# A change to a kernel

A Trainium2 kernel in raw Bass. Each change is traced through the code before it is run; then its result is given, and at the end why.

## The inputs

From the reference program:

~~~python
kernel_name = 'mk_flamingo_gated_d2_seqx_r8_786ae6'
~~~

The reference program's inputs, by name, type and shape:

~~~text
x: float32 [16, 56, 128]
ctx_1024: float32 [16, 1500, 128]
mask_BxS2_ff1: float32 [16, 1500]
mask_BxS2_if1: int32 [16, 1500]
g_xattn: float32 [2]
g_ffn: float32 [2]
L0_xattn_wq: float32 [128, 128]
L0_xattn_wk: float32 [128, 128]
L0_xattn_wv: float32 [128, 128]
L0_xattn_ln_gamma: float32 [128]
L0_xattn_ln_beta: float32 [128]
L0_xattn_dense_w: float32 [128, 128]
L0_xattn_dense_b: float32 [128]
L0_ffn_w_gate: float32 [512, 128]
L0_ffn_w_up: float32 [512, 128]
L0_ffn_w_down: float32 [128, 512]
L1_xattn_W_q: float32 [128, 128]
L1_xattn_b_q: float32 [128]
L1_xattn_W_k: float32 [128, 128]
L1_xattn_b_k: float32 [128]
L1_xattn_W_v: float32 [128, 128]
L1_xattn_b_v: float32 [128]
L1_xattn_W_o: float32 [128, 128]
L1_xattn_b_o: float32 [128]
L1_ffn_gate_w: float32 [8, 128]
L1_ffn_w1: float32 [512, 8, 128]
L1_ffn_b1: float32 [8, 512]
L1_ffn_w2: float32 [128, 8, 512]
L1_ffn_b2: float32 [8, 128]
~~~

## The kernel

This version passes the check below. Parts that the changes do not touch are left out, as marked.

~~~python
from contextlib import ExitStack
import concourse.bass as bass
from concourse import mybir
ALU = mybir.AluOpType
ACT = mybir.ActivationFunctionType
AX = mybir.AxisListType
F32 = mybir.dt.float32
BF16 = mybir.dt.bfloat16
I32 = mybir.dt.int32
B, S, D = 16, 56, 128
S2 = 1500
H, DK = 16, 8
T, TK = 12, 125
GT, NG = 4, 3
NT = B // 2
HALF = 64
COLS = NT * 128
INNER = 512
FC = INNER // 128
E = 8
HQ = H * S
HQ2 = HQ // 2
CH = HQ // 128
KC = 3
KCW = S2 // KC
PAIRW = 2 * S
PW = 32
NPAIR = H // 2
SLOTS = 2 * NG
KVW = D + H
# ... lines 31 to 56 stand in the diff
        sems = {}
        def sem(name):
            if name not in sems:
                sems[name] = ctx.enter_context(nc.semaphore(name))
            return sems[name]
# ... lines 62 to 64 left out
        att = sb("att", [128, NT, D])
        xT = sb("xT", [128, COLS])
        qT = sb("qT", [128, COLS])
# ... lines 68 to 71 left out
        ident = sb("ident", [128, 128])
# ... lines 73 to 86 stand in the diff
        wkv_mean = sb("wkv_mean", [128, 2])
        wq0_sb = sb("wq0_sb", [128, D])
        dense_sb = sb("dense_sb", [128, D])
        bq_sb = sb("bq_sb", [128, 1])
        bk_sb = sb("bk_sb", [128, 1])
        wq1_sb = sb("wq1_sb", [128, D])
        wk1_sb = sb("wk1_sb", [128, D])
        wv1_sb = sb("wv1_sb", [128, D])
        wo1_sb = sb("wo1_sb", [128, 4, D])
# ... lines 96 to 98 left out
        mi = sb("mi", [128, B * T], I32)
# ... lines 100 to 104 left out
        cT = [sb(f"cT{n}", [128, S2]) for n in range(2)]
        kvall = sb("kvall", [128, B, KVW])
# ... lines 107 to 111 left out
        arena = sb("arena", [128, 8240])
        KN = arena[:, 0:3072].rearrange("p (s t d) -> p s t d", s=6, t=GT)
        VN = arena[:, 3072:6192].rearrange("p (s t d) -> p s t d", s=6, t=GT)
        SQ = arena[:, 6192:8240].rearrange("p (s n) -> p s n", s=2)
        hid = arena[:, 0:4096].rearrange("p (t n) -> p t n", t=NT)
# ... lines 117 to 133 stand in the diff
        wdnb = sb("wdnb", [128, FC, D], BF16)
# ... lines 135 to 137 left out
        xqb = sb("xqb", [128, NT, D], BF16)
        xqT = sb("xqT", [128, COLS], BF16)
        amax = sb("amax", [128, NT])
        qs = sb("qs", [128, NT])
        cg = sb("cg", [128, NT])
# ... lines 143 to 153 stand in the diff
        pg = sb("pg", [128, NT, E])
# ... lines 155 to 157 left out
        ps = ctx.enter_context(nc.psum_tensor("ps", [128, 8, 512], F32))
# ... lines 159 to 163 left out
        def bc(ap, n, shape):
            return ap.unsqueeze(n).broadcast_to(shape)
        @block.sync
        def _(sp):
# ... lines 168 to 175 left out
            def load_ctx0(b, par, wait):
                if wait:
                    sp.wait_ge(sem("y_ready"), NG * (b - 1))
                sp.dma_start(cT[par][:], ctxT[:, bass.ds(b * S2, S2)]).then_inc(sem(f"ctx0_in{par}"), 16)
            def pair0(i):
                for par in range(2):
                    load_ctx0(2 * i + par, par, not (isinstance(i, int) and i == 0))
            pair0(0)
# ... lines 184 to 193 stand in the diff
                sp.dma_start(mixed[b].rearrange("(h s) e -> s h e", h=H),
                             att[r:r + S, b // 2, :].rearrange("s (h e) -> s h e", h=H)).then_inc(sem("mix_out"), 16)
            sp.wait_ge(sem("mix_out"), 16 * B)
            for par in range(2):
# ... lines 198 to 222 stand in the diff
            sp.wait_ge(sem("moe_done"), 2 * E)
            for par in range(2):
# ... lines 225 to 231 stand in the diff
                for t in range(NT):
                    ins = nc.tensor.transpose(bank4(bank)[:, t, :], src[:, t, :], ident[:])
# ... lines 234 to 263 left out
                ins.then_inc(sem("y_ready"), 1)
# ... lines 265 to 279 left out
            def pair(i):
                first = isinstance(i, int) and i == 0
                last = isinstance(i, int) and i == B // 2 - 1
# ... lines 283 to 285 left out
                for g in range(NG):
                    if not last:
# ... lines 288 to 300 stand in the diff
            project_tiles(xT, dense_sb[:], 6, "dense_ps")
# ... lines 302 to 335 left out
            pe.wait_ge(sem("xT1_ready"), 1)
# ... lines 337 to 397 stand in the diff
                n = b * T + t
                pe.wait_ge(sem("p_ready"), n + 1)
                if t == 0 and not first:
                    pe.wait_ge(sem("o_ready"), b - 1)
                for p in range(NPAIR):
                    r, c = PW * (p % 4), PAIRW * (p // 4)
                    ins = nc.tensor.matmul(ps[r:r + PW, 6 + par, c:c + PAIRW], Vp[par][0:TK, t, p, :],
# ... lines 405 to 443 stand in the diff
            for t in range(NT):
# ... lines 445 to 447 left out
            def up(e, par, first):
                pe.wait_ge(sem(f"w1_in{par}"), loads(e, par))
# ... lines 450 to 490 left out
        def _(act):
# ... lines 492 to 494 left out
            act.wait_ge(sem("setup_done"), 1)
# ... lines 496 to 505 left out
                act.wait_ge(sem("y_ready"), n + 1)
# ... lines 507 to 514 left out
            def values(n, k):
                act.wait_ge(sem("kn_ready"), n + 1)
                act.wait_ge(sem("kv_done"), n + 1)
                for t in range(GT):
                    c0 = 1024 * (k % NG) + 256 * t + D
# ... lines 520 to 522 left out
            def pair(i):
                first = isinstance(i, int) and i == 0
                for par in range(2):
                    for g in range(NG):
# ... lines 527 to 530 left out
                            values(n - 1, (k - 1) % SLOTS)
# ... lines 532 to 537 stand in the diff
            ln_std(4, eps_ln)
            act.wait_ge(sem("xqT_ps"), 1)
            nc.scalar.copy(xqT[:], ps[:, 4, :].bitcast(BF16)).then_inc(sem("xqT_ready"), 1)
# ... lines 541 to 547 left out
            for t in range(NT):
                act.wait_ge(sem("hqT_ps"), t + 1)
                nc.scalar.copy(hqT[:, t, :, :].rearrange("p c n -> p (c n)"),
                               ps[:, 4 + t % 2, :].bitcast(BF16)[:, 0:INNER]).then_inc(sem("hqT_ready"), 1)
            ln_std(5, eps_ln)
            act.wait_ge(sem("xT1_ps"), 1)
# ... lines 554 to 567 stand in the diff
                if not (first and t < 2):
                    act.wait_ge(sem("pv_done"), n - 1)
                act.wait_ge(sem("kb_ready"), 1)
                src = ps[0:TK, 2 * (t % 2):2 * (t % 2) + 2, 0:HQ2]
# ... lines 572 to 587 stand in the diff
            act.wait_ge(sem("logit_ready"), 1)
            nc.scalar.activation(pr[:], pr[:], ACT.Exp).then_inc(sem("pexp_ready"), 1)
            def inner(e, par, first_pair):
                act.wait_ge(sem(f"b1_in{par}"), loads(e, par))
                if first_pair and par == 0:
                    act.wait_ge(sem("pads_ready"), 1)
                for u in range(8):
# ... lines 595 to 598 left out
                    dst = hT[:, par, c, 512 * k:512 * k + 512].rearrange("p (b q) -> p b q", q=HALF)[:, :, 0:S]
# ... lines 600 to 607 left out
        def _(pool):
            def keys(b, par, g, first):
# ... lines 610 to 616 left out
                nc.gpsimd.tensor_tensor(kn, kn, bc(row[0:TK, GAMMA, :], 1, [TK, GT, D]),
                                        ALU.mult).then_inc(sem("kg_ready"), 1)
                pool.wait_ge(sem("kg_ready"), n + 1)
                nc.gpsimd.tensor_tensor(kn, kn, bc(row[0:TK, BETA, :], 1, [TK, GT, D]),
                                        ALU.add).then_inc(sem("kb0_ready"), 1)
            def pair(i):
                for par in range(2):
# ... lines 624 to 646 stand in the diff
            steps = [0]
            def step(ins):
                steps[0] += 1
                ins.then_inc(sem("dve_step"), 1)
                dve.wait_ge(sem("dve_step"), steps[0])
# ... lines 652 to 674 left out
            step(v.memset(att[:], 0.0))
# ... lines 676 to 686 stand in the diff
            dve.wait_ge(sem("wkv_in"), 16)
# ... lines 688 to 762 left out
            for t in range(NT):
                ins = v.tensor_tensor(att[:, t, :].rearrange("p (h d) -> p h d", h=H),
# ... lines 765 to 770 stand in the diff
                            apply_absolute_value=True).then_inc(sem("wabs_ready"), 1)
# ... lines 772 to 816 left out
            for t in range(NT):
                dve.wait_ge(sem("silu_ready"), t + 1)
                v.scalar_tensor_tensor(hid[:, t, :], ps[:, 2 + t % 2, :], cu[:, t:t + 1], silu[:, t % 2, :],
                                       ALU.mult, ALU.mult).then_inc(sem("hid_ready"), 1)
# ... lines 821 to 825 left out
            for t in range(NT):
                ins = v.scalar_tensor_tensor(x[:, t, :], bank4(6)[:, t, :], cd[:, t:t + 1], x[:, t, :],
# ... lines 828 to 904 stand in the diff
            v.memset(hT[:, :, :, :].rearrange("p s c (b q) -> p (s c b) q", q=HALF)[:, :, S:HALF],
# ... lines 906 to 910 left out
            v.tensor_tensor(pr[:], lg, bc(pm[:], 2, full3), ALU.subtract).then_inc(sem("logit_ready"), 1)
# ... lines 912 to 948 left out
def _layout(v):
# ... lines 950 to 957 left out
    wo = np.zeros((4, PW, 2, 2, D), f)
# ... lines 959 to 964 stand in the diff
    sel = np.zeros((128, 128), f)
# ... lines 966 to 968 left out
    return {
# ... lines 970 to 972 left out
# ... lines 973 to 989 stand in the diff
        "w1": v["L1_ffn_w1"].transpose(2, 1, 0).reshape(D, E * INNER),
        "b1": v["L1_ffn_b1"].reshape(E * FC, 128).T,
        "w2": v["L1_ffn_w2"].transpose(1, 2, 0).reshape(E, FC, 128, D).transpose(2, 0, 1, 3).reshape(128, E * INNER),
# ... lines 993 to 998 stand in the diff
# ... lines 999 to 1010 left out
~~~

## The check

Each version is built for the chip and then run in the instruction-level simulator with its race detector on. The run must end, and the outputs must be finite and agree with the reference within bounds. A version can fail by a data race, a semaphore race, a deadlock, NaN or inf, wrong values, a read of memory that it has not written, or a refusal by the build. The simulator fills memory that was never written with NaN and refuses most reads of bytes that still belong to an earlier tile.

## Change 1, to the kernel above

~~~diff
--- before.py
+++ after.py
@@ -31,26 +31,50 @@
 EPS_LN, EPS_IN = 1e-5, 1e-6
 ROUND = 12582912.0
 SCALE = 1.0 / float(DK) ** 0.5
+KEY_PART = (0, 0, 0, 1, 1, 2)
+QUERY_PART = (0, 1, 2, 0, 1, 0)
+STACK = len(KEY_PART)
+ROWS = 2 * DK
+ONES = STACK * ROWS
+KSW = NPAIR * S2 + 128 - TK
 MXS = [f"MX{n}" for n in range(CH * KC)]
-PREP = ["K0", "K1", "K2", "V0", "V1", "V2"] + MXS + ["SH"]
-FULL = ["K0", "K1", "K2", "DEN", "V0", "V1", "V2", "WO"] + MXS + ["SH"]
-def aux_at(w, unit, full):
-    if not full:
-        return (0 if isinstance(w, int) and w < 0 else len(PREP)) + PREP.index(unit)
-    if isinstance(w, int) and w >= B - 1:
-        return 2 * len(PREP) + len(FULL) * (B - 2) + 2 * (w - (B - 1)) + ["DEN", "WO"].index(unit)
-    return w * len(FULL) + (2 * len(PREP) - len(FULL)) + FULL.index(unit)
-def prepared(b):
-    return len(PREP) if isinstance(b, int) and b == 0 else len(FULL) * b + (2 * len(PREP) - len(FULL))
-def loads(b, par):
-    return 8 * b + (16 - 8 * par)
+PLACES = [["V0", "MX0", "MX1"], ["V1", "MX2", "DEN"], ["V2", "MX3", "MX4"], ["WO", "MX5", "MX6"],
+          ["K0", "MX7", "MX8"], ["K1", "MX9", "MX10"], ["K2", "MX11", "MX12"], ["MX13", "MX14", "MX15"],
+          ["MX16", "MX17", None], ["MX18", "MX19", None], ["MX20", None, None], ["SH", None, None]]
+FULL = [u for places in PLACES for u in places if u]
+EARLY = ["K0", "K1", "K2", "K0'", "K1'", "K2'", "V0", "V1", "V2"]
+PREP = EARLY + MXS + ["SH"]
+SECOND = [u for u in FULL if u not in ("DEN", "WO")]
+NEXT_LAST = [u for u in FULL if u[0] != "K"]
+ENDS = ["DEN", "WO"]
+def units(w):
+    if not isinstance(w, int):
+        return FULL
+    return PREP if w < 0 else SECOND if w == 0 else ENDS if w >= B - 1 else NEXT_LAST if w == B - 2 else FULL
+def aux_start(w):
+    if isinstance(w, int):
+        return 0, sum(len(units(k)) for k in range(-1, w))
+    return len(FULL), len(PREP) + len(SECOND) - len(FULL)
+def aux_at(w, unit):
+    m, c = aux_start(w)
+    c += units(w).index(unit)
+    return c if m == 0 else w * m + c
+def bank_of(w, unit):
+    return (aux_start(w)[1] + units(w).index(unit)) % 2
+def emptied(w, unit):
+    m, c = aux_start(w)
+    c += units(w).index(unit)
+    return c // 2 + 1 if m == 0 else w * (m // 2) + (c // 2 + 1)
+def loads(b, par, n=1):
+    return 8 * n * b + (16 - 8 * par) * n
 def in_pairs(eng, body, pairs):
     body(0)
     with eng.Fori(1, pairs - 1) as i:
         body(i)
     body(pairs - 1)
 def build(nc, xh, ctxT, m0, m1, gates, rows, bq, bk, wkv0, wq0, dense0, wg0, wu0, wd0, wq1, wk1, wv1, wo1,
-          gatew, w1, b1, w2, b2, ident_in, hmask_in, den_sel_in, rank_in, out):
+          gatew, w1, b1, w2, b2, bv, ident_in, hmask_in, hmask1_in, pmask_in,
+          den_sel_in, rank_in, out):
     with ExitStack() as ctx:
         def sb(name, shape, dt=F32):
             return ctx.enter_context(nc.sbuf_tensor(name, shape, dt))
@@ -73,14 +97,17 @@
         identb = sb("identb", [128, 128], BF16)
         onesf = sb("onesf", [128, 128])
         hmask = sb("hmask", [128, H])
+        hmask1 = sb("hmask1", [128, H])
+        pmask = sb("pmask", [128, 2])
+        bv_sb = sb("bv_sb", [128, 2])
         den_sel = sb("den_sel", [128, 128])
         rank = sb("rank", [128, NT, E])
         eps_ln = sb("eps_ln", [128, 1])
         eps_in = sb("eps_in", [128, 1])
         gate_sb = sb("gate_sb", [128, 4])
         th = sb("th", [128, 4])
-        row = sb("row", [128, 5, D])
-        GAMMA, BETA, DENSE_B, B_V, B_O = range(5)
+        row = sb("row", [128, 4, D])
+        GAMMA, BETA, DENSE_B, B_O = range(4)
         gmask = sb("gmask", [128, D])
         bmask = sb("bmask", [128, D])
         wkv = sb("wkv", [128, 2, D])
@@ -117,17 +144,6 @@
         hqb = arena[:, 4096:6144].bitcast(BF16).rearrange("p (t n) -> p t n", t=NT)
         hqT = arena[:, 6144:8192].bitcast(BF16).rearrange("p (t c n) -> p t c n", t=NT, c=FC)
         hT = arena[:, 0:8192].rearrange("p (s c n) -> p s c n", s=2, c=FC)
-        KT = [[sb(f"KT{n}_{k}", [128, S2]) for k in range(2)] for n in range(2)]
-        QH = [[sb(f"QH{n}_{k}", [128, H // 2, S]) for k in range(2)] for n in range(2)]
-        Kb = [sb(f"Kb{n}", [128, S2], BF16) for n in range(2)]
-        Qb = [sb(f"Qb{n}", [128, H, S], BF16) for n in range(2)]
-        Vp = [sb(f"Vp{n}", [128, T, NPAIR, PW]) for n in range(2)]
-        P = [sb(f"P{n}", [128, HQ]) for n in range(2)]
-        mx = sb("mx", [128, CH, KC])
-        mneg = sb("mneg", [128, CH], BF16)
-        O = sb("O", [128, 2 * PAIRW])
-        rden = sb("rden", [128, 2 * PAIRW])
-        On = sb("On", [128, 2 * PAIRW])
         wgu = sb("wgu", [128, 2, INNER])
         wdn = sb("wdn", [128, FC, D])
         wgub = sb("wgub", [128, 2, INNER], BF16)
@@ -143,11 +159,25 @@
         cu = sb("cu", [128, NT])
         cd = sb("cd", [128, NT])
         silu = sb("silu", [128, 2, INNER])
+        KP = [[sb(f"KP{n}_{k}", [128, S2], BF16) for k in range(3)] for n in range(2)]
+        krest = kvall[:, :, :].rearrange("p b n -> p (b n)")[:, 0:S2]
+        QP = [wgub[:].rearrange("p k n -> p (k n)"), xqb[:].rearrange("p t d -> p (t d)"), xqT[:]]
+        QD = [[sb(f"QD{n}_{k}", [128, 2, S], BF16) for k in range(3)] for n in range(2)]
+        KS = [sb("KS0", [128, KSW], BF16)[:], arena[:, 0:KSW // 2 + 1].bitcast(BF16)[:, 0:KSW]]
+        QS = [sb(f"QS{n}", [128, HQ], BF16) for n in range(2)]
+        Qb = [sb(f"Qb{n}", [128, H, S], BF16) for n in range(2)]
+        Vp = [sb(f"Vp{n}", [128, T, NPAIR, PW]) for n in range(2)]
+        P = [sb(f"P{n}", [128, HQ]) for n in range(2)]
+        mx = sb("mx", [128, CH, KC])
+        mneg = sb("mneg", [128, CH], BF16)
+        O = sb("O", [128, 2 * PAIRW])
+        rden = sb("rden", [128, 2 * PAIRW])
+        On = sb("On", [128, 2 * PAIRW])
         gw_sb = sb("gw_sb", [128, E])
         b1_sb = [sb(f"b1_{n}", [128, FC]) for n in range(2)]
         b2_sb = sb("b2_sb", [64, NT, D])
-        w1_sb = [sb(f"w1_{n}", [128, INNER]) for n in range(2)]
-        w2_sb = [sb(f"w2_{n}", [128, FC, D]) for n in range(2)]
+        w1_sb = [wgu[:, n, :] for n in range(2)]
+        w2_sb = [silu[:, n, :].rearrange("p (c d) -> p c d", c=FC) for n in range(2)]
         pr = sb("pr", [128, NT, E])
         pc = sb("pc", [128, NT, E])
         ph = sb("ph", [128, NT, E])
@@ -184,10 +214,14 @@
             with sp.Fori(1, B // 2) as i:
                 pair0(i)
             for dst, src in ((dense_sb[:], dense0), (wgu[:, 0, :], wg0), (wgu[:, 1, :], wu0), (wdn[:], wd0),
-                             (mi[0:TK, :], m1), (bq_sb[:], bq), (bk_sb[:], bk), (wq1_sb[:], wq1), (wk1_sb[:], wk1),
+                             (mi[0:TK, :], m1), (hmask1[:], hmask1_in), (pmask[:], pmask_in),
+                             (bv_sb[:], bv), (bq_sb[:], bq), (bk_sb[:], bk), (wq1_sb[:], wq1), (wk1_sb[:], wk1),
                              (wv1_sb[:], wv1), (wo1_sb[:], wo1), (den_sel[:], den_sel_in), (rank[:], rank_in),
                              (gw_sb[:], gatew), (b2_sb[:], b2)):
                 sp.dma_start(dst, src).then_inc(sem("late_in"), 16)
+            for par in range(2):
+                sp.wait_ge(sem("y_ready"), NG * (B - 1 + par))
+                sp.dma_start(cT[par][:], ctxT[:, S2 * par:S2 * par + S2]).then_inc(sem(f"ctx1_in{par}"), 16)
             sp.wait_ge(sem("att0_ready"), 1)
             for b in range(B):
                 r = HALF * (b % 2)
@@ -198,25 +232,40 @@
                 sp.dma_start(att[HALF * par:HALF * par + S, :, :],
                              mixed.rearrange("(i two) (s j) e -> two s i (j e)", two=2, s=S)[par]
                              ).then_inc(sem("mix_in"), 16)
+            def load_ctx1(w, par):
+                sp.wait_ge(sem("aux_ready"), aux_at(w - 1, "V2") + 1)
+                sp.dma_start(cT[par][:], ctxT[:, bass.ds((w + 2) * S2, S2)]).then_inc(sem(f"ctx1_in{par}"), 16)
+            def stack(b, par, first_pair):
+                if not first_pair:
+                    sp.wait_ge(sem("sc_ready"), T * (b - 1))
+                sp.wait_ge(sem("kp3_ready"), b + 1)
+                for j, part in enumerate(KEY_PART):
+                    sp.dma_start(KS[par][ROWS * j:ROWS * j + ROWS, 0:NPAIR * S2].rearrange("r (p n) -> r p n", p=NPAIR),
+                                 KP[par][part][:]).then_inc(sem(f"stacked{par}"), 16)
+                sp.wait_ge(sem("q_ready"), b + 1)
+                for j, part in enumerate(QUERY_PART):
+                    sp.dma_start(QS[par][ROWS * j:ROWS * j + ROWS, :].rearrange("r (p n) -> r p n", p=NPAIR),
+                                 QD[par][part][:].rearrange("p k s -> p (k s)")).then_inc(sem(f"stacked{par}"), 16)
             def pair1(i):
+                fixed = isinstance(i, int)
                 for par in range(2):
-                    b = 2 * i + par
-                    if isinstance(i, int) and i == 0:
-                        sp.wait_ge(sem("y_ready"), NG * (B - 1 + par))
-                    else:
-                        sp.wait_ge(sem("aux_free"), len(FULL) * (b - 2) + len(PREP))
-                    sp.dma_start(cT[par][:], ctxT[:, bass.ds(b * S2, S2)]).then_inc(sem(f"ctx1_in{par}"), 16)
-            pair1(0)
-            with sp.Fori(1, B // 2) as i:
-                pair1(i)
+                    w = 2 * i + par
+                    if not (fixed and w + 2 >= B):
+                        load_ctx1(w, par)
+                    if not (fixed and w == B - 1):
+                        if fixed and w == 0:
+                            sp.wait_ge(sem("ks1_ready"), 1)
+                        stack(w + 1, 1 - par, fixed and w == 0)
+            stack(0, 0, True)
+            in_pairs(sp, pair1, B // 2)
             def experts(i):
                 for par in range(2):
                     e = 2 * i + par
                     if not (isinstance(i, int) and i == 0):
                         sp.wait_ge(sem("down_ready"), 2 * (e - 1))
-                    sp.dma_start(w1_sb[par][:], w1[:, bass.ds(e * INNER, INNER)]).then_inc(sem(f"w1_in{par}"), 16)
+                    sp.dma_start(w1_sb[par], w1[:, bass.ds(e * INNER, INNER)]).then_inc(sem(f"w1_in{par}"), 16)
                     sp.dma_start(b1_sb[par][:], b1[:, bass.ds(e * FC, FC)]).then_inc(sem(f"b1_in{par}"), 16)
-                    sp.dma_start(w2_sb[par][:], w2[:, bass.ds(e * INNER, INNER)]).then_inc(sem(f"w2_in{par}"), 16)
+                    sp.dma_start(w2_sb[par], w2[:, bass.ds(e * INNER, INNER)]).then_inc(sem(f"w2_in{par}"), 16)
             experts(0)
             with sp.Fori(1, E // 2) as i:
                 experts(i)
@@ -225,7 +274,7 @@
                 sp.dma_start(out.rearrange("(i two) s d -> two s i d", two=2)[par],
                              x[HALF * par:HALF * par + S, :, :]).then_inc(sem("out_done"), 16)
             sp.wait_ge(sem("out_done"), 32)
-        LATE = 15 * 16
+        LATE = 18 * 16
         @block.tensor
         def _(pe):
             def transpose_tiles(src, bank, done):
@@ -288,13 +337,66 @@
                         y_group(2 * i + 2, 0, g, False)
                     kv_group(2 * i + 1, 1, g, first)
             in_pairs(pe, pair, B // 2)
+            def fill(w, unit, b, par):
+                bank = 4 + bank_of(w, unit)
+                if not (isinstance(w, int) and w < 0 and unit in EARLY[0:2]):
+                    pe.wait_ge(sem(f"aux_free{bank - 4}"), emptied(w, unit) - 1)
+                if unit[0] == "K":
+                    k = int(unit[1])
+                    if unit[-1] == "'":
+                        b, par = 1, 1
+                    if k == 0:
+                        if isinstance(b, int) and b == 0:
+                            pe.wait_ge(sem("late_in"), LATE)
+                        pe.wait_ge(sem(f"ctx1_in{par}"), loads(b, par))
+                    ins = nc.tensor.matmul(ps[:, bank, 0:KCW], wk1_sb[:], cT[par][:, KCW * k:KCW * k + KCW],
+                                           start=True, stop=True)
+                elif unit[0] == "V":
+                    g = int(unit[1])
+                    for t in range(GT):
+                        c0 = (GT * g + t) * TK
+                        ins = nc.tensor.matmul(ps[0:TK, bank, 128 * t:128 * t + 128], cT[par][:, c0:c0 + TK],
+                                               wv1_sb[:], start=True, stop=True)
+                elif unit[:2] == "MX":
+                    c, k = divmod(int(unit[2:]), KC)
+                    if c == 0 and k == 0:
+                        pe.wait_ge(sem("q_ready"), b + 1)
+                        pe.wait_ge(sem("kp1_ready"), KC * (b + 1))
+                    q = Qb[par][:].rearrange("p h s -> p (h s)")
+                    ins = nc.tensor.matmul(ps[:, bank, 0:KCW], q[:, 128 * c:128 * c + 128],
+                                           KP[par][0][:, KCW * k:KCW * k + KCW], start=True, stop=True)
+                elif unit == "SH":
+                    pe.wait_ge(sem("mneg_ready"), b + 1)
+                    for c in range(CH):
+                        for k in range(2):
+                            lo, hi = max(128 * c, HQ2 * k), min(128 * c + 128, HQ2 * k + HQ2)
+                            if lo < hi:
+                                r = ONES - 32 * k
+                                ins = nc.tensor.matmul(ps[r:r + 1, bank, lo - HQ2 * k:hi - HQ2 * k],
+                                                       mneg[:, c:c + 1], identb[:, lo - 128 * c:hi - 128 * c],
+                                                       start=True, stop=True)
+                elif unit == "DEN":
+                    pe.wait_ge(sem("o_ready"), b + 1)
+                    ins = nc.tensor.matmul(ps[:, bank, 0:2 * PAIRW], den_sel[:], O[:], start=True, stop=True)
+                else:
+                    pe.wait_ge(sem("on_ready"), b + 1)
+                    for c in range(2):
+                        for k in range(2):
+                            lhs = On[:, PAIRW * c + S * k:PAIRW * c + S * k + S]
+                            ins = nc.tensor.matmul(ps[HALF * par:HALF * par + S, bank, 0:D], lhs,
+                                                   wo1_sb[:, 2 * c + k, :], start=(c + k == 0), stop=(c + k == 2))
+                ins.then_inc(sem("aux_ready"), 1)
             pe.wait_ge(sem("kv_read"), B)
             for b in range(B):
                 t, r = b // 2, HALF * (b % 2)
                 ins = nc.tensor.matmul(ps[r:r + HALF, t // 3, KVW * (t % 3):KVW * (t % 3) + KVW],
                                        qT[:, HALF * b:HALF * b + HALF], kvall[:, b, :], start=True, stop=True)
             ins.then_inc(sem("nd_ready"), 1)
+            for unit in EARLY:
+                fill(-1, unit, 0, 0)
             pe.wait_ge(sem("mix_in"), 32)
+            for unit in ("V1", "V2"):
+                pe.wait_ge(sem(f"aux_free{bank_of(-1, unit)}"), emptied(-1, unit))
             transpose_tiles(att, 4, "attT_ps")
             pe.wait_ge(sem("attT_ready"), 1)
             pe.wait_ge(sem("late_in"), LATE)
@@ -337,61 +439,19 @@
             for k in range(2):
                 ins = nc.tensor.matmul(ps[:, 2 + k, :], wq1_sb[:], xT[:, 512 * k:512 * k + 512], start=True, stop=True)
             ins.then_inc(sem("q1_ps"), 1)
-            def fill(w, unit, full, b, par):
-                u = aux_at(w, unit, full)
-                bank = 4 + (PREP if not full else ["DEN", "WO"] if isinstance(w, int) and w >= B - 1 else FULL
-                            ).index(unit) % 2
-                if not (isinstance(w, int) and w < 0 and unit in ("K0", "K1")):
-                    pe.wait_ge(sem("aux_free"), u - 1)
-                if unit[0] == "K":
-                    k = int(unit[1])
-                    if k == 0:
-                        pe.wait_ge(sem(f"ctx1_in{par}"), loads(b, par))
-                    ins = nc.tensor.matmul(ps[:, bank, 0:KCW], wk1_sb[:], cT[par][:, KCW * k:KCW * k + KCW],
-                                           start=True, stop=True)
-                elif unit[0] == "V":
-                    g = int(unit[1])
-                    for t in range(GT):
-                        c0 = (GT * g + t) * TK
-                        ins = nc.tensor.matmul(ps[0:TK, bank, 128 * t:128 * t + 128], cT[par][:, c0:c0 + TK],
-                                               wv1_sb[:], start=True, stop=True)
-                elif unit[:2] == "MX":
-                    c, k = divmod(int(unit[2:]), KC)
-                    if c == 0 and k == 0:
-                        pe.wait_ge(sem("q_ready"), b + 1)
-                        pe.wait_ge(sem("kb_copied"), b + 1)
-                    q = Qb[par][:].rearrange("p h s -> p (h s)")
-                    ins = nc.tensor.matmul(ps[:, bank, 0:KCW], q[:, 128 * c:128 * c + 128],
-                                           Kb[par][:, KCW * k:KCW * k + KCW], start=True, stop=True)
-                elif unit == "SH":
-                    pe.wait_ge(sem("mneg_ready"), b + 1)
-                    for c in range(CH):
-                        for k in range(2):
-                            lo, hi = max(128 * c, HQ2 * k), min(128 * c + 128, HQ2 * k + HQ2)
-                            if lo < hi:
-                                r = HALF - HALF * k
-                                ins = nc.tensor.matmul(ps[r:r + 1, bank, lo - HQ2 * k:hi - HQ2 * k],
-                                                       mneg[:, c:c + 1], identb[:, lo - 128 * c:hi - 128 * c],
-                                                       start=True, stop=True)
-                elif unit == "DEN":
-                    pe.wait_ge(sem("o_ready"), b + 1)
-                    ins = nc.tensor.matmul(ps[:, bank, 0:2 * PAIRW], den_sel[:], O[:], start=True, stop=True)
-                else:
-                    pe.wait_ge(sem("on_ready"), b + 1)
-                    for c in range(2):
-                        for k in range(2):
-                            lhs = On[:, PAIRW * c + S * k:PAIRW * c + S * k + S]
-                            ins = nc.tensor.matmul(ps[HALF * par:HALF * par + S, bank, 0:D], lhs,
-                                                   wo1_sb[:, 2 * c + k, :], start=(c + k == 0), stop=(c + k == 2))
-                ins.then_inc(sem("aux_ready"), 1)
             def scores(b, par, t, k, first):
                 n = b * T + t
                 if t == 0 and k == 0:
-                    pe.wait_ge(sem("aux_free"), prepared(b))
+                    pe.wait_ge(sem(f"stacked{par}"), loads(b, par, 2 * STACK))
+                    w = b - 1
+                    pe.wait_ge(sem(f"aux_free{bank_of(w, 'SH')}"), emptied(w, "SH"))
                 if k == 0 and not (first and t < 2):
                     pe.wait_ge(sem("p_ready"), n - 1)
-                ins = nc.tensor.matmul(ps[0:TK, 2 * (t % 2) + k, 0:HQ2], KT[par][k][:, TK * t:TK * t + TK],
-                                       QH[par][k][:].rearrange("p h s -> p (h s)"), start=True, stop=True)
+                for p in range(4 * k, 4 * k + 4):
+                    c0 = S2 * p + TK * t
+                    ins = nc.tensor.matmul(ps[:, 2 * (t % 2) + k, PAIRW * (p % 4):PAIRW * (p % 4) + PAIRW],
+                                           KS[par][:, c0:c0 + 128], QS[par][:, PAIRW * p:PAIRW * p + PAIRW],
+                                           start=True, stop=True)
                 if k == 1:
                     ins.then_inc(sem("sc_ready"), 1)
             def weigh(b, par, t, first):
@@ -405,39 +465,33 @@
                                            P[t % 2][0:TK, PAIRW * p:PAIRW * p + PAIRW],
                                            start=(t == 0 and p < 4), stop=(t == T - 1), skip_group_check=True)
                 ins.then_inc(sem("pv_done"), 1)
-            def window(b, par, first_pair, last):
-                full = not (first_pair and par == 0)
+            def window(w, par, first_pair):
                 def unit_at(t, place):
-                    unit = UNITS_AT[t][place]
-                    if unit in ("DEN", "WO"):
-                        if full:
-                            fill(b, unit, full, b - 1, 1 - par)
-                    elif unit and not last:
-                        fill(b, unit, full, b + 1, 1 - par)
+                    unit = PLACES[t][place]
+                    if unit in units(w):
+                        b = w - 1 if unit in ENDS else w + 2 if unit[0] == "K" else w + 1
+                        fill(w, unit, b, par if unit[0] == "K" else 1 - par)
+                first = first_pair and par == 0
                 for t in range(T):
-                    scores(b, par, t, 0, first_pair and par == 0)
+                    scores(w, par, t, 0, first)
                     unit_at(t, 0)
-                    scores(b, par, t, 1, first_pair and par == 0)
+                    scores(w, par, t, 1, first)
                     unit_at(t, 1)
                     if t > 0:
-                        weigh(b, par, t - 1, first_pair)
-                    elif full:
-                        weigh(b - 1, 1 - par, T - 1, first_pair)
+                        weigh(w, par, t - 1, first_pair)
+                    elif not first:
+                        weigh(w - 1, 1 - par, T - 1, first_pair)
                     unit_at(t, 2)
-            order = ["K0", "K1", None, "K2", None, "DEN", "V0", "V1", "V2", "WO"] + MXS
-            order += [None] * (3 * (T - 1) - len(order)) + ["SH", None, None]
-            UNITS_AT = [order[3 * t:3 * t + 3] for t in range(T)]
-            pe.wait_ge(sem("q1T_ready"), 1)
-            for unit in PREP:
-                fill(-1, unit, False, 0, 0)
+            for unit in PREP[len(EARLY):]:
+                fill(-1, unit, 0, 0)
             def pair1(i):
                 fixed = isinstance(i, int)
-                window(2 * i, 0, fixed and i == 0, False)
-                window(2 * i + 1, 1, fixed and i == 0, fixed and i == B // 2 - 1)
+                for par in range(2):
+                    window(2 * i + par, par, fixed and i == 0)
             in_pairs(pe, pair1, B // 2)
             weigh(B - 1, 1, T - 1, False)
-            fill(B, "DEN", True, B - 1, 1)
-            fill(B, "WO", True, B - 1, 1)
+            fill(B, "DEN", B - 1, 1)
+            fill(B, "WO", B - 1, 1)
             pe.wait_ge(sem("ln_done"), 3)
             transpose_tiles(xn, 0, "xT2_ps")
             pe.wait_ge(sem("xT2_ready"), 1)
@@ -532,6 +586,30 @@
                         deviation(n, k)
             in_pairs(act, pair, B // 2)
             values(NG * B - 1, SLOTS - 1)
+            def values1(w, g, b, par):
+                act.wait_ge(sem("aux_ready"), aux_at(w, f"V{g}") + 1)
+                if g == 0 and not (isinstance(b, int) and b < 2):
+                    act.wait_ge(sem("pv_done"), T * (b - 1))
+                bank = bank_of(w, f"V{g}")
+                nc.scalar.copy(Vp[par][0:TK, GT * g:GT * g + GT, :, 1:1 + 2 * DK],
+                               ps[0:TK, 4 + bank, :].rearrange("p (t j d) -> p t j d", t=GT, j=NPAIR)
+                               ).then_inc(sem(f"aux_free{bank}"), 1)
+            def key_part1(w, unit, b, par):
+                k = int(unit[1])
+                act.wait_ge(sem("aux_ready"), aux_at(w, unit) + 1)
+                nc.scalar.activation(KP[par][0][:, KCW * k:KCW * k + KCW], ps[:, 4 + bank_of(w, unit), 0:KCW],
+                                     ACT.Identity, bias=bk_sb[:]).then_inc(sem("kp1_ready"), 1)
+            def key_part2(b, par):
+                act.wait_ge(sem("krest_ready"), KC * (b + 1))
+                nc.scalar.copy(KP[par][1][:], krest).then_inc(sem("kp2_ready"), 1)
+            for unit in EARLY:
+                if unit[0] == "K":
+                    b = 1 if unit[-1] == "'" else 0
+                    key_part1(-1, unit, b, b)
+                    if unit[1] == "2":
+                        key_part2(b, b)
+                else:
+                    values1(-1, int(unit[1]), 0, 0)
             act.wait_ge(sem("attT_ps"), 1)
             nc.scalar.copy(xT[:], ps2[:, 2048:3072]).then_inc(sem("attT_ready"), 1)
             ln_std(3, eps_in)
@@ -554,14 +632,6 @@
             nc.scalar.copy(xT[:], ps2[:, 0:1024]).then_inc(sem("xT1_ready"), 1)
             act.wait_ge(sem("q1_ps"), 1)
             nc.scalar.activation(qT[:], ps2[:, 1024:2048], ACT.Identity, bias=bq_sb[:]).then_inc(sem("q1T_ready"), 1)
-            def keys_copy(w, full, b, par):
-                act.wait_ge(sem("aux_free"), aux_at(w, "K2", full) + 1)
-                if not (isinstance(b, int) and b < 2):
-                    act.wait_ge(sem("mneg_ready"), b - 1)
-                for k in range(2):
-                    rows = slice(HALF * k, HALF * k + HALF)
-                    ins = nc.scalar.copy(Kb[par][rows, :], KT[par][k][rows, :])
-                ins.then_inc(sem("kb_copied"), 1)
             def exponentials(b, par, t, first):
                 n = b * T + t
                 act.wait_ge(sem("sc_ready"), n + 1)
@@ -572,16 +642,28 @@
                 nc.scalar.activation(P[t % 2][0:TK, :].rearrange("p (k n) -> p k n", k=2), src, ACT.Exp,
                                      scale=kscale[0:TK, bass.ds(n, 1)],
                                      bias=kbias[0:TK, bass.ds(n, 1)]).then_inc(sem("p_ready"), 1)
-            keys_copy(-1, False, 0, 0)
+            def take_sums(b, par):
+                act.wait_ge(sem("pv_done"), T * (b + 1))
+                if not (isinstance(b, int) and b == 0):
+                    act.wait_ge(sem("on_ready"), b)
+                nc.scalar.copy(O[:], ps[:, 6 + par, 0:2 * PAIRW]).then_inc(sem("o_ready"), 1)
             def pair1(i):
                 fixed = isinstance(i, int)
                 for par in range(2):
-                    first = fixed and i == 0 and par == 0
+                    w = 2 * i + par
+                    has = units(w)
                     for t in range(T):
-                        exponentials(2 * i + par, par, t, first)
-                        if t == 1 and not (fixed and 2 * i + par == B - 1):
-                            keys_copy(2 * i + par, not first, 2 * i + par + 1, 1 - par)
+                        exponentials(w, par, t, fixed and w == 0)
+                        if t == 0 and "DEN" in has:
+                            take_sums(w - 1, 1 - par)
+                        if t < NG and f"V{t}" in has:
+                            values1(w, t, w + 1, 1 - par)
+                        if 4 <= t < 4 + KC and f"K{t - 4}" in has:
+                            key_part1(w, f"K{t - 4}", w + 2, par)
+                        if t == 8 and "K0" in has:
+                            key_part2(w + 2, par)
             in_pairs(act, pair1, B // 2)
+            take_sums(B - 1, 1)
             ln_std(6, eps_ln)
             act.wait_ge(sem("xT2_ps"), 1)
             nc.scalar.copy(xT[:], ps2[:, 0:1024]).then_inc(sem("xT2_ready"), 1)
@@ -624,23 +706,31 @@
                     for g in range(NG):
                         keys(2 * i + par, par, g, isinstance(i, int) and i == 0)
             in_pairs(pool, pair, B // 2)
-            def prep(b, par, first_pair):
+            def key_part3(b, par):
+                pool.wait_ge(sem("kp2_ready"), b + 1)
+                nc.gpsimd.tensor_tensor(KP[par][2][:], krest, KP[par][1][:], ALU.subtract).then_inc(sem("kp3_ready"), 1)
+            def queries(b, par, first_pair):
                 if not first_pair:
-                    pool.wait_ge(sem("sc_ready"), T * (b - 1))
-                pool.wait_ge(sem("q1T_ready"), 1)
-                for k in range(2):
-                    rows = slice(HALF * k, HALF * k + HALF)
-                    shape = [HALF, H // 2, S]
-                    nc.gpsimd.tensor_tensor(QH[par][k][rows, :, :], bc(qT[rows, bass.ds(b * HALF, S)], 1, shape),
-                                            bc(hmask[rows, H // 2 * k:H // 2 * k + H // 2], 2, shape), ALU.mult)
-                    shape = [HALF, H, S]
-                    ins = nc.gpsimd.tensor_tensor(Qb[par][rows, :, :], bc(qT[rows, bass.ds(b * HALF, S)], 1, shape),
-                                                  bc(hmask[rows, :], 2, shape), ALU.mult)
-                ins.then_inc(sem("q_ready"), 1)
+                    pool.wait_ge(sem("aux_ready"), aux_at(b - 3, MXS[-1]) + 1)
+                    pool.wait_ge(sem(f"stacked{par}"), loads(b - 2, par, 2 * STACK))
+                for k in range(3):
+                    nc.gpsimd.tensor_tensor(QD[par][k][:], bc(QP[k][:, bass.ds(b * HALF, S)], 1, [128, 2, S]),
+                                            bc(pmask[:], 2, [128, 2, S]), ALU.mult)
+                nc.gpsimd.tensor_tensor(Qb[par][:], bc(QP[0][:, bass.ds(b * HALF, S)], 1, [128, H, S]),
+                                        bc(hmask1[:], 2, [128, H, S]), ALU.mult).then_inc(sem("q_ready"), 1)
+            for b in range(2):
+                key_part3(b, b)
+            pool.wait_ge(sem("qp_ready"), 1)
+            for b in range(2):
+                queries(b, b, True)
             def pair1(i):
                 for par in range(2):
-                    prep(2 * i + par, par, isinstance(i, int) and i == 0)
-            in_pairs(pool, pair1, B // 2)
+                    b = 2 * i + par + 2
+                    queries(b, par, False)
+                    key_part3(b, par)
+            pair1(0)
+            with pool.Fori(1, B // 2 - 1) as i:
+                pair1(i)
         @block.vector
         def _(dve):
             v = nc.vector
@@ -676,11 +766,10 @@
             for n in range(2):
                 v.memset(Vp[n][:, :, :, 0:1], 1.0)
             for n in range(2):
-                for k in range(2):
-                    data, spare = slice(HALF * k, HALF * k + HALF), slice(HALF - HALF * k, 128 - HALF * k)
-                    v.memset(KT[n][k][spare, :], 1.0)
-                    ins = v.memset(QH[n][k][spare, :, :], 0.0)
-            ins.then_inc(sem("setup_done"), 1)
+                v.memset(QS[n][ONES:128, :], 0.0)
+            v.memset(KS[0][:, NPAIR * S2:], 0.0)
+            step(v.memset(KS[0][ONES:128, 0:NPAIR * S2], 1.0))
+            v.memset(Qb[0][0:1, 0, 0:2], 0.0).then_inc(sem("setup_done"), 1)
             dve.wait_ge(sem("x_in"), 32)
             layernorm(1, x, xn, "ln_done")
             step(v.tensor_copy(identb[:], ident[:]))
@@ -765,6 +854,18 @@
                                       nd(t)[:, 0:D].rearrange("p (h d) -> p h d", h=H),
                                       bc(xn[:, t, H:2 * H], 2, [128, H, DK]), ALU.mult)
             ins.then_inc(sem("att0_ready"), 1)
+            def key_rest(w, unit, b, par):
+                k = int(unit[1])
+                dve.wait_ge(sem("kp1_ready"), KC * b + k + 1)
+                if k == 0 and not (isinstance(b, int) and b == 0):
+                    dve.wait_ge(sem("kp3_ready"), b)
+                bank = bank_of(w, unit)
+                cols = slice(KCW * k, KCW * k + KCW)
+                v.scalar_tensor_tensor(krest[:, cols], ps[:, 4 + bank, 0:KCW], bk_sb[:], KP[par][0][:, cols],
+                                       ALU.add, ALU.subtract).then_inc(sem(f"aux_free{bank}"), 1)
+            for unit in EARLY[0:6]:
+                b = 1 if unit[-1] == "'" else 0
+                key_rest(-1, unit, b, b)
             dve.wait_ge(sem("late_in"), LATE)
             v.tensor_reduce(wabs[:, 0:2], wgu[:], AX.X, ALU.add, apply_absolute_value=True)
             v.tensor_reduce(wabs[:, 2:3], wdn[:].rearrange("p c n -> p (c n)"), AX.X, ALU.add,
@@ -828,77 +929,67 @@
                                              ALU.mult, ALU.add)
             step(ins)
             layernorm(5, x, xn, "ln_done")
-            def empty(w, unit, full, b, par):
-                u = aux_at(w, unit, full)
-                bank = 4 + (PREP if not full else ["DEN", "WO"] if isinstance(w, int) and w >= B - 1 else FULL
-                            ).index(unit) % 2
-                dve.wait_ge(sem("aux_ready"), u + 1)
-                early = isinstance(b, int) and b < 2
-                if unit[0] == "K":
-                    k = int(unit[1])
-                    if k == 0 and not early:
+            dve.wait_ge(sem("q1T_ready"), 1)
+            step(v.tensor_copy(QP[0], qT[:]))
+            step(v.tensor_tensor(qT[:], qT[:], QP[0], ALU.subtract))
+            step(v.tensor_copy(QP[1], qT[:]))
+            v.tensor_tensor(QP[2], qT[:], QP[1], ALU.subtract).then_inc(sem("qp_ready"), 1)
+            v.memset(KS[1][:, NPAIR * S2:], 0.0)
+            v.memset(KS[1][ONES:128, 0:NPAIR * S2], 1.0).then_inc(sem("ks1_ready"), 1)
+            def empty(w, unit, b, par):
+                bank = bank_of(w, unit)
+                dve.wait_ge(sem("aux_ready"), aux_at(w, unit) + 1)
+                if unit[:2] == "MX":
+                    c, k = divmod(int(unit[2:]), KC)
+                    if c == 0 and k == 0 and not (isinstance(b, int) and b == 0):
+                        dve.wait_ge(sem("mneg_ready"), b)
+                    ins = v.tensor_reduce(mx[:, c, k:k + 1], ps[:, 4 + bank, 0:KCW], AX.X, ALU.max)
+                elif unit == "SH":
+                    if not (isinstance(b, int) and b < 2):
                         dve.wait_ge(sem("sc_ready"), T * (b - 1))
-                    for j in range(2):
-                        rows = slice(HALF * j, HALF * j + HALF)
-                        ins = v.tensor_scalar(KT[par][j][rows, KCW * k:KCW * k + KCW], ps[rows, bank, 0:KCW],
-                                              bk_sb[rows, :], None, ALU.add)
-                elif unit[0] == "V":
-                    g = int(unit[1])
-                    if g == 0 and not early:
-                        dve.wait_ge(sem("pv_done"), T * (b - 1))
-                    dst = Vp[par][0:TK, GT * g:GT * g + GT, :, 1:1 + 2 * DK]
-                    src = ps[0:TK, bank, :].rearrange("p (t j d) -> p t j d", t=GT, j=NPAIR)
-                    bias = bc(row[0:TK, B_V, :].rearrange("p (j d) -> p j d", j=NPAIR), 1, [TK, GT, NPAIR, 2 * DK])
-                    ins = v.tensor_tensor(dst, src, bias, ALU.add)
-                elif unit[:2] == "MX":
-                    c, k = divmod(int(unit[2:]), KC)
-                    ins = v.tensor_reduce(mx[:, c, k:k + 1], ps[:, bank, 0:KCW], AX.X, ALU.max)
-                elif unit == "SH":
                     for k in range(2):
-                        r = HALF - HALF * k
-                        ins = v.tensor_copy(QH[par][k][r:r + 1, :, :].rearrange("p h s -> p (h s)"),
-                                            ps[r:r + 1, bank, 0:HQ2])
+                        r = ONES - 32 * k
+                        ins = v.tensor_copy(QS[par][ONES:ONES + 1, HQ2 * k:HQ2 * k + HQ2],
+                                            ps[r:r + 1, 4 + bank, 0:HQ2])
                 elif unit == "DEN":
-                    ins = v.reciprocal(rden[:], ps[:, bank, 0:2 * PAIRW])
+                    ins = v.reciprocal(rden[:], ps[:, 4 + bank, 0:2 * PAIRW])
                 else:
-                    dst = att[HALF * par:HALF * par + S, bass.ds(TILE_OF(b, par), 1), :]
-                    ins = v.tensor_copy(dst, ps[HALF * par:HALF * par + S, bank, 0:D].unsqueeze(1))
-                ins.then_inc(sem("aux_free"), 1)
+                    dst = att[HALF * par:HALF * par + S, bass.ds(b // 2, 1), :]
+                    ins = v.tensor_copy(dst, ps[HALF * par:HALF * par + S, 4 + bank, 0:D].unsqueeze(1))
+                ins.then_inc(sem(f"aux_free{bank}"), 1)
                 if unit == "DEN":
-                    dve.wait_ge(sem("aux_free"), u + 1)
-                    v.tensor_tensor(On[:], O[:], rden[:], ALU.mult).then_inc(sem("on_ready"), 1)
-            def TILE_OF(b, par):
-                return b // 2
-            def take_sums(b, par):
-                dve.wait_ge(sem("pv_done"), T * (b + 1))
-                v.tensor_copy(O[:], ps[:, 6 + par, 0:2 * PAIRW]).then_inc(sem("o_ready"), 1)
-            def maxima(w, full):
-                dve.wait_ge(sem("aux_free"), aux_at(w, MXS[-1], full) + 1)
+                    dve.wait_ge(sem(f"aux_free{bank}"), emptied(w, unit))
+                    v.tensor_tensor(On[:], O[:], rden[:], ALU.mult).then_inc(sem("on_mul"), 1)
+                    dve.wait_ge(sem("on_mul"), b + 1)
+                    on3 = On[:].rearrange("p (c n) -> p c n", c=2)
+                    v.tensor_tensor(on3, on3, bc(bv_sb[:], 2, [128, 2, PAIRW]), ALU.add).then_inc(sem("on_ready"), 1)
+            def maxima(w):
+                for unit in MXS[-2:]:
+                    dve.wait_ge(sem(f"aux_free{bank_of(w, unit)}"), emptied(w, unit))
                 v.tensor_reduce(mneg[:], mx[:], AX.X, ALU.max, negate=True).then_inc(sem("mneg_ready"), 1)
-            for unit in PREP:
+            def window(w, par):
+                for unit in units(w):
+                    if unit[0] == "V":
+                        continue
+                    if unit == "SH":
+                        maxima(w)
+                    if unit[0] == "K":
+                        key_rest(w, unit, w + 2, par)
+                    elif unit in ENDS:
+                        empty(w, unit, w - 1, 1 - par)
+                    else:
+                        empty(w, unit, w + 1, 1 - par)
+            for unit in MXS + ["SH"]:
                 if unit == "SH":
-                    maxima(-1, False)
-                empty(-1, unit, False, 0, 0)
+                    maxima(-1)
+                empty(-1, unit, 0, 0)
             def pair1(i):
-                fixed = isinstance(i, int)
                 for par in range(2):
-                    w = 2 * i + par
-                    full = not (fixed and w == 0)
-                    last = fixed and w == B - 1
-                    if full:
-                        take_sums(w - 1, 1 - par)
-                    for unit in (["DEN", "WO"] if last else FULL if full else PREP):
-                        if unit in ("DEN", "WO"):
-                            empty(w, unit, full, w - 1, 1 - par)
-                        else:
-                            if unit == "SH":
-                                maxima(w, full)
-                            empty(w, unit, full, w + 1, 1 - par)
+                    window(2 * i + par, par)
             in_pairs(dve, pair1, B // 2)
-            take_sums(B - 1, 1)
-            empty(B, "DEN", True, B - 1, 1)
-            empty(B, "WO", True, B - 1, 1)
-            dve.wait_ge(sem("aux_free"), aux_at(B, "WO", True) + 1)
+            empty(B, "DEN", B - 1, 1)
+            empty(B, "WO", B - 1, 1)
+            dve.wait_ge(sem(f"aux_free{bank_of(B, 'WO')}"), emptied(B, "WO"))
             step(v.tensor_tensor(att[:], att[:], rows_of(B_O), ALU.add))
             step(v.scalar_tensor_tensor(x[:], att[:], th[:, 1:2], x[:], ALU.mult, ALU.add))
             layernorm(6, x, xn, "ln_done")
@@ -959,6 +1050,9 @@
     woT = v["L1_xattn_W_o"].T.reshape(2, 4, 2, DK, D)
     for k in range(2):
         wo[:, 1 + DK * k:1 + DK * k + DK, :, k, :] = woT[:, :, k].transpose(1, 2, 0, 3)
+    bv = np.zeros((4, PW, 2), f)
+    bv[:, 1:1 + 2 * DK] = v["L1_xattn_b_v"].reshape(2, 4, 2 * DK).transpose(1, 2, 0)
+    order = np.arange(D).reshape(NPAIR, 2 * DK).T.reshape(D)
     b2 = np.zeros((NT, E, NT, D), f)
     for t in range(NT):
         b2[t, :, t] = v["L1_ffn_b2"]
@@ -973,17 +1067,18 @@
         "m1": mask(v["mask_BxS2_if1"]),
         "gates": rep(np.concatenate([v["g_xattn"], v["g_ffn"]])),
         "rows": rep(np.stack([v["L0_xattn_ln_gamma"], v["L0_xattn_ln_beta"], v["L0_xattn_dense_b"],
-                              v["L1_xattn_b_v"], v["L1_xattn_b_o"]])),
-        "bq": v["L1_xattn_b_q"].reshape(D, 1),
-        "bk": v["L1_xattn_b_k"].reshape(D, 1),
+                              v["L1_xattn_b_o"]])),
+        "bq": v["L1_xattn_b_q"][order].reshape(D, 1),
+        "bk": v["L1_xattn_b_k"][order].reshape(D, 1),
+        "bv": bv.reshape(128, 2),
         "wkv0": np.stack([v["L0_xattn_wk"], v["L0_xattn_wv"]], axis=1),
         "wq0": v["L0_xattn_wq"],
         "dense0": v["L0_xattn_dense_w"],
         "wg0": v["L0_ffn_w_gate"].T,
         "wu0": v["L0_ffn_w_up"].T,
         "wd0": v["L0_ffn_w_down"].T.reshape(FC, 128, D).transpose(1, 0, 2),
-        "wq1": v["L1_xattn_W_q"].T,
-        "wk1": v["L1_xattn_W_k"].T,
+        "wq1": v["L1_xattn_W_q"][order].T,
+        "wk1": v["L1_xattn_W_k"][order].T,
         "wv1": v["L1_xattn_W_v"].T,
         "wo1": wo.reshape(128, 4, D),
         "gatew": v["L1_ffn_gate_w"].T,
@@ -993,6 +1088,8 @@
         "b2": b2.reshape(NT * E, NT, D),
         "ident_in": np.eye(128, dtype=f),
         "hmask_in": np.repeat(np.eye(H, dtype=f), DK, axis=0),
+        "hmask1_in": np.repeat(np.eye(H, dtype=f), DK, axis=0)[order],
+        "pmask_in": np.repeat(np.eye(2, dtype=f), HALF, axis=0),
         "den_sel_in": sel,
         "rank_in": np.broadcast_to(np.arange(E, 0, -1).astype(f), (128, NT, E)),
     }
~~~

### Trace

**Step 1. The hunks in order.**
- Constants: `aux_free` is split per bank, with new `PLACES`, `EARLY`, `units`, `aux_at`, `bank_of`, `emptied`. `loads` gains a factor n.
- Tiles: `hmask1`, `pmask` and `bv_sb` are new and `row` shrinks to 4. KT, QH and Kb go. KP (three bf16 parts), QD, KS, QS and `krest` (a view of kvall) come in. w1 and w2 move into wgu and silu.
- sync: three more late loads, early ctx1 loads, and `load_ctx1`/`stack` with `stacked{par}`.
- tensor: `fill` moves up, EARLY units run before the mix, and scores use KS/QS in pairs.
- scalar: `values1`, `key_part1`, `key_part2`, `take_sums`.
- gpsimd: `key_part3`, `queries`.
- vector: `key_rest`, the query split, a new `empty` and `window`.
- layout: `order`, `bv`, masks.

**Step 2. Unit counts.** CH = 896/128 = 7, so there are 21 MX units. FULL is 3 V + WO + DEN + 3 K + 21 + SH = 30. PREP is 9 + 21 + 1 = 31, SECOND is 28, NEXT_LAST is 27. The dynamic start is 30w + 29; at w = 1 this is 59 = 31 + 28. `emptied` gives 15w + (29 + idx)//2 + 1, and an even 30w keeps the parity. At w = 15 the static sum is 31 + 28 + 13·30 + 27 = 476. The numbering is consistent at first, middle and last trips.

**Step 3. Late loads.** The list now holds dense, wg, wu, wdn, m1, hmask1, pmask, bv, bq, bk, wq1, wk1, wv1, wo1, den_sel, rank, gatew, b2: 18 DMAs, which `LATE = 18 * 16` equals.

**Step 4. Stack arithmetic.** STACK = 6, ROWS = 16, ONES = 96. Each stack is 12 DMAs of +16 = 192. `loads(0,0,12)` = 192, `loads(1,1,12)` = 96 + 96 = 192, and `loads(2,0,12)` = 384. KSW = 12003, and the last slice starts at 10500 + 1375 and ends at 12003, in bounds. KS[1] takes 6002 of the arena's 8240 words. With `order`, partition r·8 + p holds pair p, row r, so the source's flat order matches `r (p n)`; the two shapes differ but the element counts are equal. `pmask` splits at 64, which is r = 8. The values line up.

**Step 5. Banks of the early units.** K0 fills bank 4, K1 bank 5, K2 bank 4, K0' bank 5, K1' bank 4, K2' bank 5. K2 waits for `aux_free0` >= `emptied(-1,"K2") - 1` = 1, K0' for `aux_free1` >= 1. Who frees them? `key_rest` on the vector engine ends with

`ALU.add, ALU.subtract).then_inc(sem(f"aux_free{bank}"), 1)`

after `dve.wait_ge(sem("kp1_ready"), KC * b + k + 1)`, so scalar's read of the same bank precedes it and the two never collide. Scalar's `key_part1` increments `kp1_ready` once per unit: 1, 2, 3 for batch 0. PE, ACT and DVE thus pass K0, K1 and K2.

**Step 6. The next scalar instruction.** The scalar loop over EARLY runs K0, K1, K2 and then `if unit[1] == "2": key_part2(b, b)`. That function is

`act.wait_ge(sem("krest_ready"), KC * (b + 1))`

For b = 0 the wait is `krest_ready` >= 3. Which instruction increments `krest_ready`? `key_rest` is the only writer of `krest`, and its single increment goes to `aux_free{bank}`. Going through every `then_inc` in the change: `late_in`, `ctx1_in`, `stacked`, `w1_in`, `b1_in`, `w2_in`, `aux_ready`, `aux_free`, `kp1_ready`, `kp2_ready`, `o_ready`, `kp3_ready`, `q_ready`, `setup_done`, `qp_ready`, `ks1_ready`, `on_mul`, `on_ready`, `mneg_ready`. None is `krest_ready`.

Could an omitted line do it? Omitted lines are untouched by the change, no removed line names `krest` or `krest_ready`, and the view itself is introduced here. The write after which it would be signalled is printed in full. So nothing raises it.

**Step 7. Who is caught.** `sem(name)` creates a semaphore on demand, so the name alone is no build error. It stays at 0, and ACT stops at its first `key_part2`. `kp2_ready` never reaches 1, so Pool's `key_part3(0, 0)` waits on `pool.wait_ge(sem("kp2_ready"), b + 1)`. DVE's `key_rest` for K0' needs `kp1_ready` >= 4 and, at k = 0 with b = 1, `kp3_ready` >= 1; neither comes. PE fills K0' in bank 5 after K1 is freed and K1' in bank 4 after K2 is freed, then stops at K2', which waits for `aux_free1` >= 2. SP waits at `mix_out` or later at `kp3_ready`. Every compute engine is stuck and no path leads back.

**Step 8. Could another fault come before it?** In the early section, `krest` overlays kvall. PE's nd matmuls are the printed readers; `key_rest` follows the DVE's use of `nd`, whose signal `nd_ready` comes from those matmuls. The DVE wait on it lies in omitted lines. KP's first writes touch fresh memory. cT[0] is reloaded after `y_ready` >= 45, cT[1] after 48, past its last y group. wk1_sb and bk_sb are covered by PE's `late_in` wait, which reaches ACT through `aux_ready`. No earlier fault shows.

**Step 9. Space and operands.** Bytes per partition removed: KT 24000, QH 7168, Kb 6000, w1 and w2 8192, row 512, together 45872. Added: KP 18000, QD 1344, KS0 24006, QS 3584, masks and bv 80, together 47014. The growth is 1142 bytes; the whole total cannot be formed from the printed lines. `key_rest` has one PSUM input, one SBUF tensor and a [128,1] scalar, which is legal: the Trainium skill's PSUM page allows VectorE at most one PSUM tensor input. GpSimd operands are all SBUF.

**Step 10. Remaining places.** QS row 96 is written by SH after `sc_ready` >= T·(b−1), and the stacking DMAs wait for the same count, so reuse two windows later is ordered. `queries(b)` waits for MX20 of window b−3 and the stack of b−2, the last readers of Qb and QD. `load_ctx1(w)` waits for V2 of window w−1, the last reader of cT[par]. These close, but execution never gets there.

**Step 11. Weighing.** One fault is certain on every schedule: `krest_ready` is awaited at 3 and incremented nowhere, with no earlier failure evident. The forecast is a hang at scalar's first `key_part2`, spreading to Pool, DVE, PE and SP.

Verdict before the run: it deadlocks (chance of passing: 3 in 100).

### Result

The version deadlocked.

~~~text
DeadlockException: Deadlock detected!
simulate(): machine quiescent with 62 timeline(s) still parked — deadlock:
  core 0 I-134: parked on SemWait { wait: SyncWait { sync_type: semaphore, id: 112, ant_name: Some("kp3_ready"), wait_mode: sem_ge_imm, wait_value: Some(1), wait_reg: None }, receive_overhead_ns: 0 }
  core 0 I-3455: parked on SemWait { wait: SyncWait { sync_type: semaphore, id: 189, ant_name: Some("krest_ready"), wait_mode: sem_ge_imm, wait_value: Some(3), wait_reg: None }, receive_overhead_ns: 8 }
  core 0 I-4513: parked on SemWait { wait: SyncWait { sync_type: semaphore, id: 190, ant_name: Some("kp2_ready"), wait_mode: sem_ge_imm, wait_value: Some(1), wait_reg: None }, receive_overhead_ns: 35 }
[cut]
~~~

## Trying a fix

Step 6 found this fault. I-3455 is `key_part2` waiting for `krest_ready` 3; I-4513 is Pool's `kp2_ready` 1; I-134 awaits `kp3_ready` 1. The message is cut. `key_rest` already signals `aux_free{bank}`, so `key_part2` can await that for K1 and K2.

~~~diff
--- before.py
+++ after.py
@@ -600,6 +600,7 @@
                 nc.scalar.activation(KP[par][0][:, KCW * k:KCW * k + KCW], ps[:, 4 + bank_of(w, unit), 0:KCW],
                                      ACT.Identity, bias=bk_sb[:]).then_inc(sem("kp1_ready"), 1)
-            def key_part2(b, par):
-                act.wait_ge(sem("krest_ready"), KC * (b + 1))
+            def key_part2(w, unit, b, par):
+                for u in ("K1" + unit[2:], unit):
+                    act.wait_ge(sem(f"aux_free{bank_of(w, u)}"), emptied(w, u))
                 nc.scalar.copy(KP[par][1][:], krest).then_inc(sem("kp2_ready"), 1)
             for unit in EARLY:
@@ -608,5 +609,5 @@
                     key_part1(-1, unit, b, b)
                     if unit[1] == "2":
-                        key_part2(b, b)
+                        key_part2(-1, unit, b, b)
                 else:
                     values1(-1, int(unit[1]), 0, 0)
@@ -662,5 +663,5 @@
                             key_part1(w, f"K{t - 4}", w + 2, par)
                         if t == 8 and "K0" in has:
-                            key_part2(w + 2, par)
+                            key_part2(w, "K2", w + 2, par)
             in_pairs(act, pair1, B // 2)
             take_sums(B - 1, 1)
~~~

K1 and K2 always use opposite banks, and K0 shares K2's bank, so the two counts cover all three `krest` writes. Each later `aux_free{bank}` increment follows a PE fill that waited for the preceding count, so the waits are race-free. Filling K2 needs nothing from `key_part2`, so no cycle arises. The SBUF total and untested overlays of `kvall`, `arena` and `wgu` remain the chief risks. Chance of passing: 72 in 100.

The patched version passed the check.

The run confirms that the two `aux_free` counts let `key_part2` proceed, that the space fits, and that no second fault showed. The patched version was not run on a chip. The patch cures the fault: the copy waits for the vector instructions that write `krest`, in the opening section and in the windows alike. It adds no order beyond that and gives up nothing of the change. After the first batch, filling K2 does depend on the `key_part2` of the batch before, through `kp3_ready`, but never on that of its own batch, so there is still no cycle. No other place needs mending.

## Why change 1 failed

A `wait_ge` for a value above 0 whose semaphore nothing raises never ends. This follows from the code and the message; the Trainium skill's page on debugging hangs lists unsatisfiable semaphore waits as a cause of kernel hangs. Before the change, `keys_copy` waited on `aux_free` at the count of K2, which the vector engine's `empty` did raise. The failing version would hang on a chip too, by the same rule; not run.

The trace in hindsight. The forecast was right. Step 6 decided it: "None is `krest_ready`". Step 7 left sync "at `mix_out` or later"; the parked `kp3_ready` wait likely settles it as `stack(0, 0, True)`, since `att0_ready` comes before `key_rest` on the vector engine. Step 8 rested on left-out lines for the wait on `nd_ready`, and step 9's total could not be formed; the patched version passed with both as they stand.

To carry over. When a change adds a wait on a newly named semaphore, find the increments of that exact name and check that together they can reach the wait value; the producer may signal only under another name, as `key_rest` does with `aux_free`.
